# A change to a kernel

A Trainium2 kernel in Tile. Each change is traced through the code before it is run; then its result is given, and at the end why.

## The reference

~~~python
import numpy as np
import jax
import jax.numpy as jnp
def _softmax(x, axis=-1):
    return jax.nn.softmax(x, axis=axis)
def _gelu(x):
    return jax.nn.gelu(x, approximate=True)
def _silu(x):
    return jax.nn.silu(x)
def _sigmoid(x):
    return jax.nn.sigmoid(x)
def _layernorm(x, axis=-1, eps=1e-05):
    m = jnp.mean(x, axis=axis, keepdims=True)
    v = jnp.var(x, axis=axis, keepdims=True)
    return (x - m) / jnp.sqrt(v + eps)
def _scatter_add(tgt, idx, src, axis=0):
    return tgt.at[idx].add(src)
def _segment_sum(src, seg, n):
    return jax.ops.segment_sum(src, seg, n)
kernel_name = 'mk_seq_postln_d1_jaxref_r8_811099'
def setup_inputs(seed: int=0):
    np.random.seed(seed)
    _w = jnp.asarray
    def _L0_attn_setup():
        import jax, jax.numpy as jnp
        import numpy as np
        import math
        D_MODEL = 128
        N_HEAD = 16
        D_HEAD = D_MODEL // N_HEAD
        D_KMAP = 128
        B, L = (4, 512)
        def _fourier_kernel(x, proj_mat):
            p = jnp.einsum('blhd,dm->blhm', x, proj_mat) / math.sqrt(D_HEAD)
            return jnp.concatenate([jnp.cos(p), jnp.sin(p)], axis=-1) / math.sqrt(D_KMAP)
        key = jax.random.key(seed)
        ks = jax.random.split(key, 10)
        s = 1.0 / math.sqrt(D_MODEL)
        inp = {'x': jax.random.normal(ks[0], (B, L, D_MODEL), dtype=jnp.float32), 'proj_mat': jax.random.normal(ks[1], (D_HEAD, D_KMAP), dtype=jnp.float32), 'Wq': jax.random.uniform(ks[2], (D_MODEL, D_MODEL), minval=-s, maxval=s), 'bq': jax.random.uniform(ks[3], (D_MODEL,), minval=-s, maxval=s), 'Wk': jax.random.uniform(ks[4], (D_MODEL, D_MODEL), minval=-s, maxval=s), 'bk': jax.random.uniform(ks[5], (D_MODEL,), minval=-s, maxval=s), 'Wv': jax.random.uniform(ks[6], (D_MODEL, D_MODEL), minval=-s, maxval=s), 'bv': jax.random.uniform(ks[7], (D_MODEL,), minval=-s, maxval=s), 'Wo': jax.random.uniform(ks[8], (D_MODEL, D_MODEL), minval=-s, maxval=s), 'bo': jax.random.uniform(ks[9], (D_MODEL,), minval=-s, maxval=s)}
        return inp
    _L0_attn_in = _L0_attn_setup()
    def _L0_ffn_setup():
        import jax, jax.numpy as jnp
        import numpy as np
        B, S, D = (4, 256, 128)
        EXP = 4
        H = EXP * D
        E = 8
        TOP_K = 2
        key = jax.random.key(seed)
        ks = jax.random.split(key, 8)
        scale1 = 1.0 / np.sqrt(D)
        scale2 = 1.0 / np.sqrt(H)
        x = jax.random.normal(ks[0], (B, S, D), dtype=jnp.float32)
        W1 = jax.random.uniform(ks[1], (E, D, H), jnp.float32, -scale1, scale1)
        b1 = jax.random.uniform(ks[2], (E, H), jnp.float32, -scale1, scale1)
        W2 = jax.random.uniform(ks[3], (E, H, D), jnp.float32, -scale2, scale2)
        b2 = jax.random.uniform(ks[4], (E, D), jnp.float32, -scale2, scale2)
        Wr = jax.random.uniform(ks[5], (D, E), jnp.float32, -scale1, scale1)
        br = jax.random.uniform(ks[6], (E,), jnp.float32, -scale1, scale1)
        return {'input_emb': x, 'W1': W1, 'b1': b1, 'W2': W2, 'b2': b2, 'Wr': Wr, 'br': br}
    _L0_ffn_in = _L0_ffn_setup()
    _d = {'L0_attn_x': _L0_attn_in['x'], 'L0_attn_proj_mat': _L0_attn_in['proj_mat'], 'L0_attn_Wq': _L0_attn_in['Wq'], 'L0_attn_bq': _L0_attn_in['bq'], 'L0_attn_Wk': _L0_attn_in['Wk'], 'L0_attn_bk': _L0_attn_in['bk'], 'L0_attn_Wv': _L0_attn_in['Wv'], 'L0_attn_bv': _L0_attn_in['bv'], 'L0_attn_Wo': _L0_attn_in['Wo'], 'L0_attn_bo': _L0_attn_in['bo'], 'L0_ffn_W1': _L0_ffn_in['W1'], 'L0_ffn_b1': _L0_ffn_in['b1'], 'L0_ffn_W2': _L0_ffn_in['W2'], 'L0_ffn_b2': _L0_ffn_in['b2'], 'L0_ffn_Wr': _L0_ffn_in['Wr'], 'L0_ffn_br': _L0_ffn_in['br']}
    _x0 = _d['L0_attn_x']
    _d['L0_attn_x'] = jax.random.normal(jax.random.fold_in(jax.random.key(seed), 1), (8, 512, 128), dtype=_x0.dtype)
    del _x0
    return _d
def reference(L0_attn_x, L0_attn_proj_mat, L0_attn_Wq, L0_attn_bq, L0_attn_Wk, L0_attn_bk, L0_attn_Wv, L0_attn_bv, L0_attn_Wo, L0_attn_bo, L0_ffn_W1, L0_ffn_b1, L0_ffn_W2, L0_ffn_b2, L0_ffn_Wr, L0_ffn_br):
    def _L0_attn_ref(x, proj_mat, Wq, bq, Wk, bk, Wv, bv, Wo, bo):
        import jax, jax.numpy as jnp
        import numpy as np
        import math
        D_MODEL = 128
        N_HEAD = 16
        D_HEAD = D_MODEL // N_HEAD
        D_KMAP = 128
        B, L = (4, 512)
        def _fourier_kernel(x, proj_mat):
            p = jnp.einsum('blhd,dm->blhm', x, proj_mat) / math.sqrt(D_HEAD)
            return jnp.concatenate([jnp.cos(p), jnp.sin(p)], axis=-1) / math.sqrt(D_KMAP)
        Bv, Lv, _ = x.shape
        q = (x @ Wq.T + bq).reshape(Bv, Lv, N_HEAD, D_HEAD)
        k = (x @ Wk.T + bk).reshape(Bv, Lv, N_HEAD, D_HEAD)
        v = (x @ Wv.T + bv).reshape(Bv, Lv, N_HEAD, D_HEAD)
        q_prime = _fourier_kernel(q, proj_mat)
        k_prime = _fourier_kernel(k, proj_mat)
        kv = jnp.einsum('blhm,blhd->bhmd', k_prime, v)
        out = jnp.einsum('blhm,bhmd->blhd', q_prime, kv)
        out = out.reshape(Bv, Lv, D_MODEL)
        return out @ Wo.T + bo
    def _L0_ffn_ref(input_emb, W1, b1, W2, b2, Wr, br):
        import jax, jax.numpy as jnp
        import numpy as np
        B, S, D = (4, 256, 128)
        EXP = 4
        H = EXP * D
        E = 8
        TOP_K = 2
        logits = jnp.einsum('bsd,de->bse', input_emb, Wr) + br
        route_w = jax.nn.softmax(logits, axis=-1)
        _, topk_idx = jax.lax.top_k(route_w, TOP_K)
        mask = jax.nn.one_hot(topk_idx, E, dtype=route_w.dtype).sum(-2)
        routed = route_w * mask
        routed = routed / routed.sum(axis=-1, keepdims=True)
        h = jax.nn.relu(jnp.einsum('bsd,edh->ebsh', input_emb, W1) + b1[:, None, None, :])
        expert_out = jnp.einsum('ebsh,ehd->ebsd', h, W2) + b2[:, None, None, :]
        return jnp.einsum('bse,ebsd->bsd', routed, expert_out)
    x = L0_attn_x
    x = _layernorm(x + _L0_attn_ref(x, L0_attn_proj_mat, L0_attn_Wq, L0_attn_bq, L0_attn_Wk, L0_attn_bk, L0_attn_Wv, L0_attn_bv, L0_attn_Wo, L0_attn_bo), axis=-1)
    x = _layernorm(x + _L0_ffn_ref(x, L0_ffn_W1, L0_ffn_b1, L0_ffn_W2, L0_ffn_b2, L0_ffn_Wr, L0_ffn_br), axis=-1)
    return x
_drawn_inputs = setup_inputs
def setup_inputs(seed=0):
    import zlib
    import numpy as np
    out = dict(_drawn_inputs(seed))
    spreads = {}
    factors = {'L0_attn_bq': 3.339,
     'L0_attn_bk': 2.935,
     'L0_attn_bo': 7.401,
     'L0_ffn_b1': 3.505,
     'L0_ffn_b2': 3.053}
    for name, (base, spread) in spreads.items():
        noise = np.random.default_rng([zlib.crc32(name.encode()), seed]).standard_normal(out[name].shape)
        drawn = base * np.exp(spread * noise) if base else spread * noise
        out[name] = jnp.asarray(drawn.astype(out[name].dtype))
    for name, factor in factors.items():
        out[name] = (out[name] * factor).astype(out[name].dtype)
    return out
~~~

## The kernel

This version passes the check below. Parts that the changes do not touch are left out, as marked.

~~~python
import math
from contextlib import ExitStack
import concourse.bass as bass
import concourse.tile as tile
from concourse import mybir
from concourse.ap import dram_disjoint_views
from concourse.masks import make_identity
from concourse._compat import with_exitstack
F32 = mybir.dt.float32
I32 = mybir.dt.int32
BF16 = mybir.dt.bfloat16
AF = mybir.ActivationFunctionType
# ... lines 13 to 38 left out
):
    nc = tc.nc
    B, L, D = x.shape
    P = 128
    DH, M = proj.shape
    H = D // DH
    NC = L // P
    E, _, FF = W1.shape
# ... lines 47 to 49 left out
    NS = NC + NJ
    BANKS = 4
    class InOrder:
        def __init__(self, engine):
            self.engine = engine
        def __getattr__(self, op):
            def call(*args, **kwargs):
                ins = getattr(self.engine, op)(*args, **kwargs)
# ... lines 58 to 61 left out
    sp = InOrder(nc.sync)
    const = ctx.enter_context(tc.tile_pool(name="const", bufs=1))
    io = ctx.enter_context(tc.tile_pool(name="io", bufs=2))
# ... lines 65 to 71 stand in the diff
    ps_f = ctx.enter_context(tc.tile_pool(name="ps_f", bufs=1, space=bass.MemoryType.PSUM))
    ps_p = ctx.enter_context(tc.tile_pool(name="ps_p", bufs=1, space=bass.MemoryType.PSUM))
# ... lines 74 to 80 left out
    def load_x(b):
        t = io.tile([P, NC, D], F32, tag="x", name=f"x_{b}", bufs=3)
        sp.dma_start(out=t, in_=x[b].rearrange("(p c) d -> p c d", c=NC))
# ... lines 84 to 88 left out
    proj_s = slots.tile([P, D], F32, tag="og", name="proj_s", bufs=6)[0:DH, :]
    sp.dma_start(out=proj_s, in_=proj)
    NB = E * NF
    brow = slots.tile([P, D], F32, tag="og", name="brow", bufs=6)[0 : NB + 3, :]
    sp.dma_start(out=brow[NB + 1 : NB + 2, :], in_=bk.unsqueeze(0))
    sp.dma_start(out=brow[NB : NB + 1, :], in_=bq.unsqueeze(0))
# ... lines 95 to 117 left out
    dve.tensor_reduce(
        mask, ident.rearrange("p (g j d) -> p j g d", j=NJ, d=DH), AX.XY, ALU.add
    )
    pbd = keep.tile([P, NJ * M], F32, tag="acc", name="pbd")
    npbd = keep.tile([P, NJ * M], F32, tag="acc", name="npbd")
    once = const.tile([P, P], BF16, name="once")
    pool.memset(once, 1.0)
    up = const.tile([P, 1], BF16, name="up")
    pool.memset(up, ROUND / 32)
    down = const.tile([P, 1], BF16, name="down")
# ... lines 128 to 141 stand in the diff
    def split(eng, dst, src, left):
        eng.tensor_copy(dst[:, 0, :], src)
# ... lines 144 to 157 left out
    def v_parts():
        split(dve, parts, proj_s, rest)
        split2(dve, parts, rest)
    def p_sproj(bank):
        for n in range(3):
            mm(bank[:, 0:M], pick[:, n, :], parts[:, n, :], start=(n == 0), stop=(n == 2))
    def v_sproj(bank):
# ... lines 165 to 171 left out
    DY = D + 1
    zero = keep.tile([P, 7, DY], F32, tag="got", name="zero", bufs=3)
# ... lines 174 to 191 left out
    def v_wP():
# ... lines 193 to 198 left out
    bperm = slots.tile([P, D], F32, tag="og", name="bperm", bufs=6)
    def v_bperm():
# ... lines 201 to 207 left out
    def p_bcol(bank):
# ... lines 209 to 212 left out
    def v_bcol(bank):
# ... lines 214 to 217 left out
    def p_wo(bank):
        tr(bank[:, 0:D], wnat[:, 3, :], ident)
    def v_wo(bank):
# ... lines 221 to 235 left out
    load_x(1)
    WN = FF
    wcat = tc.dram_tile([E, P, WN + NF + D], F32, name="wcat")
    w2 = const.tile([P, E, NF * D], F32, name="w2")
    for e in range(E):
        sp.dma_start(out=wcat[e, :, 0:FF], in_=W1[e])
        sp.dma_start(
            out=w2[:, e, :].rearrange("p (c d) -> p c d", d=D),
            in_=W2[e].rearrange("(c p) d -> p c d", p=P),
        )
# ... lines 246 to 258 stand in the diff
        for k in range(2):
            pool.iota(
                row_of[:, m, k, :],
                pattern=[[2, NC]],
# ... lines 263 to 280 stand in the diff
    pool.affine_select(
        ltri, ones, pattern=[[1, P]], compare_op=ALU.is_gt, fill=0.0, base=0, channel_multiplier=-1
    )
    below = const.tile([P, E + 1, E], F32, name="below")
# ... lines 285 to 287 left out
    page0 = const.tile([P, len(GROUPS), E], F32, name="page0")
    for i in range(len(GROUPS)):
# ... lines 290 to 303 left out
    def v_nb1c():
        dve.tensor_scalar(nb1c, bcol[:, 0:NB], -1.0, None, ALU.mult)
    def store_nb1c():
# ... lines 307 to 310 left out
    plan = Plan(BANKS)
    banks = [ps_f.tile([P, 512], F32, tag=f"f{n}", name=f"bank_{n}") for n in range(BANKS)]
    banks += P4
    def stats(z, mv, chunks):
# ... lines 315 to 318 left out
    class Inverse:
        def __init__(self, name):
            self.name = name
        def tile(self, tag):
            return small.tile([P, NC], F32, tag=tag, name=f"{tag}_{self.name}", bufs=6)
        def power(self, mv):
# ... lines 325 to 329 left out
        def newton(self, eng):
# ... lines 331 to 396 left out
    def prepare_shift():
        last = seqs[0].t_p[0]
# ... lines 399 to 405 left out
        last = plan.add("DVE", 0.3, v_shift, kind="v_shift", due=12, after=[last], bank="shift", free="shift")
        done = []
        for r in range(E // NG):
# ... lines 409 to 413 left out
            last = t
# ... lines 415 to 417 left out
    wr_done, bcol_done, sproj_done = [], [], []
# ... lines 419 to 432 left out
    class Sequence:
# ... lines 434 to 440 left out
        def p_xT(self, bank):
# ... lines 442 to 444 left out
        def v_xT(self, bank, copy=act_copy):
# ... lines 446 to 458 left out
        def v_qk(self, i, bank, eng):
            t = seq.tile([P, L], F32, tag="qk", name=f"{'qk'[i]}T_{self.b}", bufs=2)
# ... lines 461 to 463 left out
            else:
                act.activation(t, bank, AF.Identity, bias=bqk[:, n : n + 1], scale=scale)
# ... lines 466 to 472 stand in the diff
            split2(eng, self.parts[i], self.qk[i])
        def store_parts(self, i):
            self.parts_d[i] = tc.dram_tile([2, 3, P // 2, L], BF16, name=f"{'qk'[i]}p_d{self.b}")
            for s in range(2):
                sp.dma_start(
                    out=self.parts_d[i][s].rearrange("m r n -> r m n"),
                    in_=self.parts[i][64 * s : 64 * s + 64, :, :],
                )
        def load_parts(self, i):
            t = seq.tile([P, 2 * NJ, L], BF16, tag="qk"[i] + "s", name=f"{'qk'[i]}s_{self.b}")
            self.rows_[i] = t
            src = self.parts_d[i].rearrange("s m (d t) n -> s (m d) (t n)", d=DH)
            for s in range(2):
                for n in range(3):
                    k = min(3, NK - 3 * n)
                    r0 = 64 * s + 24 * n
                    sp.dma_start(
                        out=t[r0 : r0 + 8 * k, :, :].rearrange("q t n -> q (t n)"),
                        in_=src[s, 0 : 8 * k],
                    )
        def p_v(self, n, bank):
# ... lines 494 to 498 left out
        def v_v(self, n, bank):
# ... lines 500 to 514 left out
        def p_phase(self, i, turned):
# ... lines 516 to 518 left out
            for t in (up, down):
                for g in range(NG):
                    r0 = 32 * g
# ... lines 522 to 529 left out
        def whole(self, i):
            return self.b == 0 and i < NC
# ... lines 532 to 588 left out
        def v_aT(self, bank, copy=act_copy):
# ... lines 590 to 714 left out
        def scatter(self, k, c):
            pool.indirect_dma_start(
                ys_views[self.g.i].pop(),
                bass.IndirectOffsetOnAxis(ap=self.slot[:, k, c : c + 1], axis=0),
                self.slots[:, k, c, :],
                None,
            )
# ... lines 722 to 742 left out
        def weigh(self, c):
# ... lines 744 to 748 left out
        def total(self, c):
# ... lines 750 to 755 left out
        def store(self):
            sp.dma_start(out=out[self.b].rearrange("(p c) d -> p c d", c=NC), in_=self.o)
        def prepare(self):
# ... lines 759 to 785 left out
            for n in range(2):
# ... lines 787 to 791 left out
                self.v_done.append(add(
                    "DVE", 0.72, lambda bank, n=n: self.v_v(n, bank), kind="v_v", due=due + 2.5,
                    after=[v] + wr_done, bank=("v", b, n), free=("v", b, n), ring=("xb", b, 2),
                ))
            self.t_q = add("PE", 1.0, lambda bank: self.p_qk(0, bank), kind="p_qk0", due=due + 4, after=[e] + sproj_done[:1], bank=("q", b))
            t = add(
                "ACT", 0.7, lambda bank: self.v_qk(0, bank, act), kind="v_qk0", other=("DVE", 0.75, lambda bank: self.v_qk(0, bank, dve)), due=due + 4.3,
                after=[self.t_q] + bcol_done,
                bank=("q", b), free=("q", b), ring=("qk", (b, 0), 2),
            )
            self.q_done = self.split(0, t, due + 4.5)
# ... lines 803 to 820 stand in the diff
            for i in range(NS):
# ... lines 822 to 830 stand in the diff
                if self.b == 0 and i == NC - 1:
                    plan.give("qk", (0, 1), [p])
                if turned:
                    a0 = add("DVE", 1.2, lambda s=s: s.v_abs(0), kind="v_abs", due=k + 0.1, after=[p], ring=("f", k, 2))
                    s0 = add("ACT", 1.03, lambda s=s: s.v_sin(1), kind="v_sin", due=k + 0.1, after=[p], ring=("f", k, 2))
                    a1 = add("DVE", 1.2, lambda s=s: s.v_abs(1), kind="v_abs", due=k + 0.1, after=[a0, s0])
                    s1 = add("ACT", 1.03, lambda s=s: s.v_sin(0), kind="v_sin", due=k + 0.1, after=[a0, s0])
                    free = [a1, s1]
                    plan.give("p", k, free)
                    sin, cos_after = s1, [a0, a1]
                    sins = [s0, s1]
                else:
                    r0 = add("ACT", 1.1, lambda s=s: s.v_round(0), kind="v_round", due=k + 0.05, after=[p], ring=("f", k, 2))
# ... lines 844 to 870 left out
        def finish(self):
            add, b = plan.add, self.b
            F = NS * (b + 1) + 1.5 - 6 * self.hurry
# ... lines 874 to 883 left out
            middle = add("POOL", 0.6, self.v_middle, kind="v_middle", due=F + 0.55, after=st)
            inv = Inverse(f"y{b}")
            y0 = add("POOL", 0.3, self.v_y0, kind="v_y0", due=F + 0.2, after=zs, ring=("y", b, 3))
            t = add("POOL", 1.3, lambda: inv.power(self.mv), kind="power", due=F + 0.5, after=st)
            t = add("POOL", 1.8, lambda: inv.newton(pool), kind="newton", due=F + 0.5, after=[t], other=("DVE", 0.8, lambda: inv.newton(dve)))
            newton = t
            ys = []
            for c in range(NC):
                ys.append(add(
# ... lines 893 to 899 stand in the diff
            t = add("POOL", 1.65, self.v_chosen, kind="v_chosen", due=F + 1.6, after=[self.r1, group.t_chosen])
            group.t_chosen = t
            t = add("PE", 0.25, self.p_rank, kind="p_rank", due=F + 1.7, after=[t], bank=("rank", b))
            t = add("DVE", 1.2, self.v_rank, kind="v_rank", due=F + 1.8, after=[t, group.t_lists], bank=("rank", b), free=("rank", b))
            sc = []
# ... lines 905 to 913 stand in the diff
                n += 1
            group.t_lists = t
            group.batch(self.m, t)
            W = F + 2.5 + 6 * self.hurry
            add("POOL", 3.3, self.v_weights, kind="v_weights", due=W, after=[self.r1])
            self.acc_done = add("SP", 0.4, self.v_acc, kind="v_acc", due=W + 0.2, after=ys, land=2.8)
            plan.give("z", b, ys + [middle])
            plan.give("y", b, [y1, self.acc_done] + sc, lag=2.8)
        def end(self, ready):
# ... lines 923 to 944 left out
            for c in range(NC):
                def apply(eng, c=c):
# ... lines 947 to 949 left out
                one_ = ("DVE", 0.35, dve) if final else ("POOL", 0.5, pool)
                outs.append(add(
                    *one_[:2], lambda f=apply, eng=one_[2]: f(eng), kind="apply_o", due=None, after=[t], ring=("o", b, 2),
                    other=("ACT", 0.5, lambda f=apply: f(act)),
# ... lines 954 to 956 left out
    class Step:
# ... lines 958 to 965 left out
        def p_phase(self):
# ... lines 967 to 971 left out
        def v_abs(self, n):
# ... lines 973 to 977 left out
        def v_sin(self, n):
# ... lines 979 to 995 left out
        def v_cos(self):
            f = self.f()
            act.activation(f[:, 1, :], f[:, 1, :], AF.Sin, bias=halfpi, scale=-TWO_PI)
        def p_products(self, cs, bank):
            self.s.products(self.i, cs, self.f(), bank)
    class Group:
        def __init__(self, i):
            self.i = i
# ... lines 1004 to 1010 stand in the diff
            self.order = self.tile([P, n, E + 1], "order")
            self.shift = self.tile([P, n * E + 1], "shift")
# ... lines 1013 to 1018 stand in the diff
            last = s + 1 == GROUPS[self.i]
            if s == 0:
                dve.tensor_copy(self.fills[:, 0, :], page0[:, self.i, :])
                dve.memset(self.shift[:, 0:1], 0.0)
            fill = self.fills[:, s + 1, :]
# ... lines 1024 to 1029 stand in the diff
            run_ = small.tile([P, E + 1, E], F32, tag="run", name=f"run_{self.i}_{s}")
            dve.tensor_tensor(
                run_, new.unsqueeze(1).to_broadcast([P, E + 1, E]), below, ALU.mult
# ... lines 1033 to 1048 left out
            t0, t1 = self.stretch(s)
# ... lines 1050 to 1071 left out
            dve.tensor_copy(self.page[:, t0:t1], page)
            yield
            n = full[self.i]
# ... lines 1075 to 1080 stand in the diff
                self.yg[k] = slots.tile([P, 4, DY], F32, tag="yg", name=f"yg_{self.i}_{k}", bufs=4)
            n = self.number(self.page, t, pages[self.i] - 1)
            sp.dma_start(
                out=self.yg[k][:, i, :],
                in_=ys_d[self.i].rearrange("(n p) d -> n p d", p=P)[bass.ds(n, 1)].rearrange(
# ... lines 1086 to 1088 left out
            self.rows[t] = self.yg[k][:, i, D:DY].bitcast(I32)
        def number(self, table, t, top, engine=mybir.EngineType.SP):
            return nc.values_load(
                table[0:1, t : t + 1],
                engines=[engine],
                min_val=0,
                max_val=top,
                skip_runtime_bounds_check_because="a count of pages or experts, bounded by the lists",
            )
# ... lines 1098 to 1104 left out
        def p_block(self, k, bank):
            for i in range(self.count(k)):
                tr(bank[:, ts(i)], self.yg[k][:, i, 0:D], ident)
        def v_block(self, k, bank, copy):
# ... lines 1109 to 1111 left out
        def p_hidden(self, t, bank):
# ... lines 1113 to 1119 left out
        def v_max(self, t, bank):
# ... lines 1121 to 1127 left out
        def p_answers(self, t, bank):
# ... lines 1129 to 1131 left out
        def v_answers(self, t, bank):
            self.og[t] = slots.tile([P, D], F32, tag="og", name=f"og_{self.i}_{t}", bufs=6)
            dve.tensor_tensor(self.og[t], bank[:, 0:D], self.w.pop(t)[:, WN + NF :], ALU.add)
        def scatter(self, t):
            pool.indirect_dma_start(
                res_views[self.i].pop(),
                bass.IndirectOffsetOnAxis(ap=self.rows.pop(t), axis=0),
                self.og.pop(t),
                None,
                bounds_check=rows[self.i] - 1,
                oob_is_err=False,
            )
        def batch(self, s, listed):
            t0, t1 = self.stretch(s)
            i, add = self.i, plan.add
            base = sum(NT[:i])
            for t in range(t0, t1):
                k, n = t // 4, (base + t) / 1000
                self.t_loads.setdefault(k, []).append(
                    add(
                        "SP", 0.85, lambda t=t: self.load(t), kind="load", off=n - 0.003,
                        after=[listed] + self.scatters, land=3.6, ring=("yg", (i, k), 4),
                    )
# ... lines 1155 to 1161 stand in the diff
                        "PE", 0.6, lambda bank, k=k: self.p_block(k, bank), kind="p_block", off=0.3,
                        after=self.t_loads[k], bank=("g", i, k), ring=("yT", (i, k), 2), spare=1,
                    )
                    self.t_yT[k] = add(
                        "DVE", 0.7, lambda bank, k=k: self.v_block(k, bank, dve.tensor_copy), kind="v_block",
                        other=("ACT", 0.62, lambda bank, k=k: self.v_block(k, bank, act_copy)), off=0.3,
                        after=[p], bank=("g", i, k), free=("g", i, k),
                    )
            done = {}
            for k in range(t0 // 4, (t1 + 3) // 4):
                for t in range(4 * k, min(4 * k + 4, t1)):
# ... lines 1173 to 1178 left out
                    m = add(
                        "DVE", 0.69, lambda bank, t=t: self.v_max(t, bank), kind="v_max", off=0.3,
                        after=[h], bank=key,
                    )
                    a = add(
                        "PE", 1.06, lambda bank, t=t: self.p_answers(t, bank), kind="p_answers", off=1.05,
                        after=[m], bank=key,
                    )
                    plan.give("hT", (i, t), [a])
                    o = add(
# ... lines 1189 to 1195 stand in the diff
                    done.setdefault(k, []).append((h, s_))
                plan.give("yT", (i, k), [h for h, _ in done[k]])
                plan.give("yg", (i, k), [x for _, x in done[k]])
        def stretch(self, s):
            t0 = max(0, 2 * NC * (s - 1))
            return t0, NT[self.i] if s + 1 == GROUPS[self.i] else 2 * NC * s
    def group_of(b):
        return all_groups[max(i for i, s in enumerate(gstart) if s <= b)]
# ... lines 1204 to 1217 stand in the diff
        if b == 0:
            shift_done = prepare_shift()
    for s in seqs:
        s.finish()
    for g in all_groups:
        for s in seqs:
            if s.g is g:
                s.end(g.answers)
# ... lines 1226 to 1235 left out
class Plan:
# ... lines 1237 to 1244 left out
    def add(
        self, engine, us, fn, due=None, off=0.5, after=(), bank=None, free=None, ring=None,
        spare=0, land=0.0, step=None, take=None, kind=None, at=0.0, other=None,
    ):
        if due is None:
            off += SHIFT.get(kind, 0)
        else:
            due += SHIFT.get(kind, 0)
        if other:
            other = (*other, SHIFT.get(kind + "_other", 0))
        t = Task(
            other=other, kind=kind, engine=engine, us=us, fn=fn, due=due, off=off, after=[a for a in after if a],
            bank=bank, free=free, ring=ring, spare=spare, land=land, step=step, at=at, n=len(self.tasks),
        )
        if take:
            t.ring = (take, step, 1)
        if ring and ring[:2] not in self.named:
            self.named[ring[:2]] = t
        self.tasks.append(t)
        return t
    def give(self, ring, key, tasks, lag=0.0):
        self.gives[(ring, key)] = (tasks, lag)
    def make(self):
# ... lines 1268 to 1274 left out
        free = [(0.0, n) for n in range(self.nbanks)]
# ... lines 1276 to 1299 left out
        while any(todo.values()):
            later = []
            for e, tasks in todo.items():
# ... lines 1303 to 1346 left out
                ):
                    extra = True
                    at = max(a.end for a in self.gives[("p", last_step)][0])
                    free += [(at + self.HOP, self.nbanks + n) for n in range(4)]
            later = [x for x in later if x > now + 1e-9]
            if not later:
                assert not any(todo.values()), [
                    (e, t[0].n, t[0].bank, t[0].ring) for e, t in todo.items() if t
                ]
                break
# ... lines 1357 to 1380 stand in the diff
    "L0_attn_x", "L0_attn_proj_mat", "L0_attn_Wq", "L0_attn_bq", "L0_attn_Wk", "L0_attn_bk",
    "L0_attn_Wv", "L0_attn_bv", "L0_attn_Wo", "L0_attn_bo", "L0_ffn_W1", "L0_ffn_b1",
# ... lines 1383 to 1385 left out
def kernel(**inputs):
# ... lines 1387 to 1393 left out
    for name in _INS:
        a = _np.ascontiguousarray(inputs[name])
        arrays[f"in_{name}_dram"] = a
        args.append(nc.dram_tensor(f"in_{name}_dram", a.shape, _mybir.dt.from_np(a.dtype), kind="ExternalInput").ap())
    for i, (shape, dtype) in enumerate(_OUTS):
        dt = _mybir.dt.from_np(_np.dtype(dtype))
        args.append(nc.dram_tensor(f"out_{i}_dram", shape, dt, kind="ExternalOutput").ap())
# ... lines 1401 to 1405 left out
~~~

## The check

Each version is built for the chip and then run in the instruction-level simulator with its race detector on. The run must end, and the outputs must be finite and agree with the reference within bounds. A version can fail by a data race, a semaphore race, a deadlock, NaN or inf, wrong values, a read of memory that it has not written, or a refusal by the build. The simulator fills memory that was never written with NaN and refuses most reads of bytes that still belong to an earlier tile. Tile gives a tile its slot at its first write; tiles of one tag take their slots in the order in which the code first writes them, while other ready work may be reordered; a deadlock over slots is found when the kernel is built.

## Change 1, to the kernel above

~~~diff
--- before.py
+++ after.py
@@ -65,7 +65,7 @@
     seq = ctx.enter_context(tc.tile_pool(name="seq", bufs=1))
     small = ctx.enter_context(tc.tile_pool(name="small", bufs=2))
     feat = ctx.enter_context(tc.tile_pool(name="feat", bufs=2))
-    wpool = ctx.enter_context(tc.tile_pool(name="wpool", bufs=7))
+    wpool = ctx.enter_context(tc.tile_pool(name="wpool", bufs=6))
     keep = ctx.enter_context(tc.tile_pool(name="keep", bufs=B))
     slots = ctx.enter_context(tc.tile_pool(name="slots", bufs=3))
     groups = ctx.enter_context(tc.tile_pool(name="groups", bufs=3))
@@ -128,14 +128,14 @@
     pool.memset(down, -ROUND / 32)
     PH = [ps_p.tile([P, 2, 512], F32, tag=f"p{n}", name=f"p_{n}") for n in range(2)]
     P4 = [PH[g // 2][:, g % 2, :] for g in range(NG)]
-    heads = const.tile([DH, P], F32, name="heads")
+    heads = slots.tile([P, D], F32, tag="og", name="heads", bufs=6)[0:DH, :]
     dve.tensor_copy(
         heads.rearrange("e (h d) -> e h d", d=DH),
         ident[0:DH, 0:DH].unsqueeze(1).to_broadcast([DH, H, DH]),
     )
     NK = 8
     parts = const.tile([DH, 3, M], BF16, name="parts")
-    rest = const.tile([DH, M], F32, name="rest")
+    rest = slots.tile([P, D], F32, tag="og", name="rest", bufs=6)[0:DH, :]
     pick = const.tile([DH, 3, P], BF16, name="pick")
     sproj = const.tile([P, M], BF16, name="sproj")
     nsproj = const.tile([P, M], BF16, name="nsproj")
@@ -246,13 +246,13 @@
     load_x(2)
     gstart = [sum(GROUPS[:i]) for i in range(len(GROUPS))]
     NT = [NC * 2 * n + E - 1 for n in GROUPS]
-    full = [NC * n for n in GROUPS]
-    pages = [f * (E - 1) + t for f, t in zip(full, NT)]
+    full = [NC * n + 1 for n in GROUPS]
+    pages = [f * (E - 1) + t + 1 for f, t in zip(full, NT)]
     assert L % P == 0
     ys_d = [tc.dram_tile([n * P, DY], F32, name=f"ys_{i}") for i, n in enumerate(pages)]
     rows = [2 * L * n for n in GROUPS]
     res_d = [tc.dram_tile([n, D], F32, name=f"res_{i}") for i, n in enumerate(rows)]
-    ys_views = [dram_disjoint_views(d, 2 * NC * n) for d, n in zip(ys_d, GROUPS)]
+    ys_views = [dram_disjoint_views(d, 2 * NC * n + E + 1) for d, n in zip(ys_d, GROUPS)]
     res_views = [dram_disjoint_views(d, n) for d, n in zip(res_d, NT)]
     row_of = const.tile([P, max(GROUPS), 2, NC], I32, name="row_of")
     for m in range(max(GROUPS)):
@@ -263,18 +263,6 @@
                 base=2 * L * m + k,
                 channel_multiplier=2 * NC,
             )
-    def clear(i, r0, k):
-        pool.dma_start(
-            out=ys_d[i][r0 : r0 + k * P, :].rearrange("(p k) d -> p k d", k=k),
-            in_=zero[:, 0:k, :],
-        )
-    clears = [
-        (i, P * (full[i] * e + t0), min(7, n - t0))
-        for i in range(len(GROUPS))
-        for e in range(E)
-        for n in [full[i] if e + 1 < E else NT[i]]
-        for t0 in range(0, n, 7)
-    ]
     ones = const.tile([P, P], BF16, name="ones")
     pool.memset(ones, 1.0)
     ltri = const.tile([P, P], BF16, name="ltri")
@@ -466,7 +454,7 @@
             self.qk[i] = t
         def v_split(self, i, eng):
             self.parts[i] = seq.tile(
-                [P, 3, L], BF16, tag="parts", name=f"{'qk'[i]}p_{self.b}", bufs=1
+                [P, 3, L], BF16, tag="parts", name=f"{'qk'[i]}p_{self.b}", bufs=2
             )
             split(eng, self.parts[i], self.qk[i], self.qk[i])
         def v_split2(self, i, eng):
@@ -803,18 +791,18 @@
         def split(self, i, t, due):
             add, b = plan.add, self.b
             t = add(
-                "POOL", 2.3, lambda: self.v_split(i, pool), kind="v_split", due=due, after=[t], ring=("parts", (b, i), 1),
+                "POOL", 1.9, lambda: self.v_split(i, pool), kind="v_split", due=due, after=[t], ring=("parts", (b, i), 2),
                 other=("DVE", 1.1, lambda: self.v_split(i, dve)),
             )
             t = add(
-                "POOL", 2.3, lambda: self.v_split2(i, pool), kind="v_split2", due=due, after=[t],
+                "POOL", 1.9, lambda: self.v_split2(i, pool), kind="v_split2", due=due, after=[t],
                 other=("DVE", 1.1, lambda: self.v_split2(i, dve)),
             )
             plan.give("qk", (b, i), [t])
-            s = add("SP", 0.8, lambda: self.store_parts(i), kind="store_parts", due=due, after=[t], land=2.6)
-            plan.give("parts", (b, i), [s], lag=2.6)
+            s = add("SP", 1.0, lambda: self.store_parts(i), kind="store_parts", due=due, after=[t], land=4.0)
+            plan.give("parts", (b, i), [s], lag=4.5)
             last = seqs[b - 1].t_p[NC - 1 if i else NS - 1] if b else None
-            return add("SP", 4.0, lambda: self.load_parts(i), kind="load_parts", due=due, after=[s, last] + sproj_done, land=4.5)
+            return add("SP", 2.3, lambda: self.load_parts(i), kind="load_parts", due=due, after=[s, last] + sproj_done, land=6)
         def steps(self):
             add = plan.add
             self.t_p, self.t_products = [], []
@@ -822,9 +810,9 @@
                 k = NS * self.b + i
                 turned = k in TURNED
                 s = Step(self, i, turned)
-                one_ = 1.14 if self.whole(i) else 0.65
+                one_ = 1.14 if self.whole(i) else 0.62
                 p = add(
-                    "PE", 2 * one_ + 0.2 if turned else one_, s.p_phase, kind="p_phase", due=k,
+                    "PE", 2 * one_ + (0.2 if self.whole(i) else 0.46) if turned else one_, s.p_phase, kind="p_phase", due=k,
                     after=[self.k_done if i < NC else self.q_done], take="p", step=k,
                 )
                 self.t_p.append(p)
@@ -893,7 +881,7 @@
                     "POOL", 0.5, lambda c=c: inv.apply(self.y, self.z, c, pool), kind="apply", due=F + 0.6, after=[t, y0],
                     other=("ACT", 0.5, lambda c=c: inv.apply(self.y, self.z, c, act)),
                 ))
-            y1 = add("SP", 0.4, self.v_y1, kind="v_y1", due=F + 2, after=ys, land=2.8)
+            y1 = add("SP", 0.4, self.v_y1, kind="v_y1", due=F + 2, after=ys, land=4.0)
             t = add("DVE", 1.58, lambda: self.v_route0(inv.rs), kind="v_route0", due=F + 0.9, after=[newton, middle])
             self.r1 = add("DVE", 1.3, self.v_route1, kind="v_route1", due=F + 1.5, after=[t])
             group = self.g
@@ -905,9 +893,16 @@
             for c in range(NC):
                 for k in range(2):
                     sc.append(
-                        add("POOL", 1.3, lambda k=k, c=c: self.scatter(k, c), kind="scatter", due=F + 2, after=[t, y1] + group.clears, land=3.0)
+                        add("POOL", 1.25, lambda k=k, c=c: self.scatter(k, c), kind="scatter", due=F + 2, after=[t, y1], land=3.0)
                     )
             group.scatters += sc
+            if self.m + 1 == GROUPS[group.i]:
+                for e in range(E):
+                    group.scatters.append(add(
+                        "SP", 0.85, lambda e=e: group.close(e, sp, mybir.EngineType.SP), kind="close",
+                        due=F + 1.9, after=[t], land=3.0,
+                        other=("ACT", 0.85, lambda e=e: group.close(e, act, mybir.EngineType.Activation)),
+                    ))
             n = 0
             for us in (0.9, 0.9, 0.6, 0.65):
                 t = add("DVE", us, self.v_list, kind="v_list", due=F + 2 + n / 10, after=[t])
@@ -1004,7 +999,7 @@
             self.members = []
             self.rows, self.yg, self.yT, self.w, self.w2, self.hT, self.og = {}, {}, {}, {}, {}, {}, {}
             self.t_chosen = self.t_lists = None
-            self.scatters, self.answers, self.clears = [], [], []
+            self.scatters, self.answers = [], []
             self.t_loads, self.t_yT = {}, {}
             n = GROUPS[i]
             self.fills = self.tile([P, n + 1, E], "fills")
@@ -1013,6 +1008,7 @@
             self.steps = self.tile([P, n, E], "steps")
             self.page = self.tile([P, NT[i]], "page_i", I32)
             self.expert = self.tile([P, NT[i]], "expert_i", I32)
+            self.free = self.tile([P, E], "free_i", I32)
         def tile(self, shape, tag, dtype=F32):
             return groups.tile(shape, dtype, tag=f"{tag}{self.i}", name=f"{tag}_{self.i}", bufs=1)
         def v_lists(self, s, free):
@@ -1024,6 +1020,8 @@
             half = 0.49609375
             dve.tensor_scalar(fill, free, 1.0 / P, half if last else -half, ALU.mult, ALU.add)
             dve.tensor_scalar(fill, fill, ROUND, ROUND, ALU.add, ALU.subtract)
+            if last:
+                dve.tensor_copy(self.free, free)
             new = small.tile([P, E], F32, tag="new", name=f"new_{self.i}_{s}")
             dve.tensor_tensor(new, fill, self.fills[:, s, :], ALU.subtract)
             yield
@@ -1075,6 +1073,17 @@
             dve.tensor_scalar(page, page, 1.0 / n, 0.5 - 0.5 / n, ALU.mult, ALU.subtract)
             dve.tensor_scalar(page, page, ROUND, ROUND, ALU.add, ALU.subtract)
             dve.tensor_scalar(self.expert[:, t0:t1], page, float(E - 1), None, ALU.min)
+        def close(self, e, engine, kind):
+            size = P * (8 if e + 1 == E else 1)
+            n = self.number(self.free, e, P * pages[self.i] - size, kind)
+            for r0 in range(0, size, 7 * P):
+                k = min(7 * P, size - r0) // P
+                engine.dma_start(
+                    out=ys_views[self.i].pop()[bass.ds(n + r0, k * P), :].rearrange(
+                        "(p k) d -> p k d", k=k
+                    ),
+                    in_=zero[:, 0:k, :],
+                )
         def load(self, t):
             k, i = t // 4, t % 4
             if k not in self.yg:
@@ -1155,7 +1164,7 @@
                 )
                 w = add(
                     "SP", 0.85, lambda t=t: self.weights(t), kind="weights", off=n, after=[listed, shift_done],
-                    land=4.3, ring=("w", (i, t), 7),
+                    land=4.3, ring=("w", (i, t), 6),
                 )
                 if t % 4 == 3 or t + 1 == NT[i]:
                     p = add(
@@ -1189,7 +1198,7 @@
                         "DVE", 0.28, lambda bank, t=t: self.v_answers(t, bank), kind="v_answers", off=0.2,
                         after=[a], bank=key, free=key, ring=("og", (i, t), 6),
                     )
-                    s_ = add("POOL", 1.3, lambda t=t: self.scatter(t), kind="scatter", off=0.2, after=[o], land=2.4)
+                    s_ = add("POOL", 1.25, lambda t=t: self.scatter(t), kind="scatter", off=0.2, after=[o], land=2.4)
                     plan.give("og", (i, t), [s_], lag=2.4)
                     plan.give("w", (i, t), [o])
                     self.answers.append(s_)
@@ -1204,14 +1213,6 @@
     all_groups = [Group(i) for i in range(len(GROUPS))]
     seqs = [Sequence(b) for b in range(B)]
     prepare_logits()
-    for n, (i, r0, k) in enumerate(clears):
-        all_groups[i].clears.append(
-            plan.add(
-                "POOL", 0.6, lambda i=i, r0=r0, k=k: clear(i, r0, k), kind=f"clear{i}",
-                due=0.3 * n + 8 * i, land=6, ring=("clear", n, 4),
-            )
-        )
-        plan.give("clear", n, [all_groups[i].clears[-1]], lag=6)
     for b, s in enumerate(seqs):
         s.prepare()
         s.steps()
@@ -1357,24 +1358,7 @@
             now = min(later)
 GROUPS = (6, 2)
 TURNED = frozenset(range(64))
-SHIFT = {
-    "apply": 10.85, "apply_o": -0.8, "apply_o_other": 5.4, "apply_other": -1.75, "clear0": -3.3,
-    "clear1": 10.7, "combine": 1.55, "fetch": -7.25, "load_parts": 2.35, "load_x": 5.1,
-    "newton": 0.3, "newton_o": 4.2, "newton_o_other": -15.7, "newton_other": 0.8, "p_answers":
-    -0.55, "p_bcol": 3.5, "p_block": 1.5, "p_hidden": 0.25, "p_kv": -1.3, "p_phase": -4.95,
-    "p_products": -1.65, "p_qk0": 0.25, "p_qk1": -3.25, "p_rank": -4.55, "p_shift": -2.7,
-    "p_sproj": -0.7, "p_v": 2.75, "p_wo": 2, "p_wr": 3.5, "p_xT": -0.65, "p_z": -12.7, "power":
-    -2.25, "power_o": 0.1, "scatter": -19.5, "stats": -4.8, "stats_o": -0.25, "store": 0.85,
-    "store_nb1c": 0.1, "store_parts": -1.75, "total": -9.3, "v_aT": 0.7, "v_aT_other": -0.15,
-    "v_abs": -7.85, "v_acc": -5.45, "v_answers": -3.4, "v_bcol": 4, "v_block": 0.15,
-    "v_block_other": 0.6, "v_bperm": -0.7, "v_chosen": -0.05, "v_cos": -10.7, "v_kv": -15.25,
-    "v_kvT": -0.35, "v_list": 27.85, "v_max": -14.4, "v_middle": -0.5, "v_nb1c": 0.8, "v_parts":
-    7.55, "v_qk0": -0.05, "v_qk0_other": -2.35, "v_qk1": -16.7, "v_rank": -1.15, "v_route0":
-    -5.1, "v_route1": 4.8, "v_rows": 0.3, "v_shift": 0.75, "v_sin": -6.8, "v_split": -1.55,
-    "v_split2": 0.9, "v_split2_other": -3.05, "v_split_other": 5.8, "v_sproj": 4.3, "v_v": 3.1,
-    "v_wP": -2.45, "v_weights": 1.35, "v_wo": -10.05, "v_wr": 0.45, "v_xT": -5.25, "v_xT_other":
-    -3.1, "v_y0": 4.55, "v_y1": -2.45, "v_z": 10.35, "weigh": 3.05,
-}
+SHIFT = {}
 def ts(i, size=128):
     return slice(i * size, (i + 1) * size)
 _INS = [
~~~

### Trace

Step 1. The hunks, in order.
- `wpool` goes from 7 to 6 bufs.
- `heads` and `rest` move from `const` to tag `og` (6 bufs), sliced `[0:DH, :]`.
- `full` gains 1 per group, `pages` gains 1 more, and `ys_views` gains E+1 views per group.
- `clear` and `clears` are deleted.
- Tag `parts` goes from 1 to 2 bufs, with plan ring 2.
- Several planner durations and lags change.
- The scatters lose `group.clears`. Eight `close` tasks are added at the last member of a group, on SP or ACT.
- `self.clears` is gone, `self.free` [P, E] I32 is new, and a `tensor_copy` writes it when `last`.
- `close` writes pages of `zero` at a register-held row.
- Ring `w` becomes 6, the loop over clears goes, and `SHIFT` becomes empty.

Step 2. Space, per partition. A `w` slot holds WN + NF + D = 512 + 4 + 128 = 644 floats if it matches `wcat`, 2576 B padded to 2592 B, so 2592 B are freed. `heads` and `rest` free 512 B each, 3616 B in all. The extra `parts` slot takes 3·512·2 = 3072 B, and the two `free_i` tiles take 32 B each. The sum falls by 480 B. The `og` slots are already [P, D] F32, so they do not grow. Space closes.

Step 3. Are there too many early `og` tiles? Printed are `proj_s`, `brow`, `heads`, `rest` and `bperm`, five against six slots. `rest` needs [DH, M] with M = 128 = D, so the shape is the same. `rest` is first written in `v_parts` and `heads` at once. None of them needs an `og_i_t` tile to finish. Lines 74 to 80 and 95 to 117 are left out and could hold further `og` tiles. The printed ones fit.

Step 4. Geometry of ys. Group 0 has n = 6: `full` = 25, NT = 55, `pages` = 25·7 + 55 + 1 = 231. Group 1 has n = 2: `full` = 9, NT = 23, `pages` = 63 + 23 + 1 = 87. One expert receives at most 512·6 = 3072 rows, or 24 pages. A close of one page from `free` ends by row 3200 of its stretch, exactly the 25 pages. It cannot enter the next expert, so the +1 serves this. For the last expert the close covers 8 pages: 175 + 24 + 8 = 207, below 231.

Step 5. Do the closes cover every unwritten row that a load reads? The group has 6144 pairs, 48 pages' worth. The sum of ceilings lies between 48 and 55, so up to 7 filler pages follow the last expert's own. With free = 128q + r, the ceil page ends at or before 128(q+1), and 7 more end at 128(q+8). The close reaches 128(q+8) + r. With r = 0 it reaches q+8 where only q+7 is needed. For e < 7 the close reaches past the end of the partial page. Both are covered.

Step 6. Loads of earlier stretches. For a member that is not last, the page count uses `-half`. A fraction k/128 − 0.496 rounds to zero up to k = 127 (0.992 − 0.496 = 0.496), so it is a floor. Those pages are complete before they are listed, and `load` has `after=[listed] + self.scatters`. The removed clears were not needed there. For the last member, +0.496 is a ceiling: k = 1 gives 0.504, which rounds to 1, and k = 0 gives 0.

Step 7. Expert from page with n = 25: page/25 − 0.5 + 0.02. For page 24 this is 0.48, which rounds to 0; for page 25 it is 0.52, which rounds to 1. The margin of 0.02 dwarfs the fp32 error of 1/25. `page0` is built in lines left out. Its values up to 175, or 175·128 as rows, are exact even in bf16.

Step 8. View count. Before: 2·NC·n = 48 for the scatters. Closes: seven experts pop one each, and the last has size 1024, with r0 = 0 (k = 7) and r0 = 896 (k = 1), two pops. That is 9 = E + 1. Group 1: 16 + 9 = 25. No pop meets an empty list.

Step 9. Are the accesses by separate views really disjoint? Scatters of expert e write rows below `free[e]`, and closes write from `free[e]` up. The last expert's two DMAs cover [n, n+896) and [n+896, n+1024). Nothing overlaps. Early loads read full pages below `free`. Loads of the last stretch come after the closes in the plan, since the closes are appended to `group.scatters` before `group.batch`.

Step 10. Bounds and operands. `number(..., P * pages - size, kind)` bounds n. The largest row touched is n + 1024 ≤ P·pages. The offset comes from an I32 table converted by `tensor_copy` from exact integers below 2^24, and the queues are SP and ACT, which may issue plain copies. `zero[:, 0:k, :]` has 7 pages, k ≤ 7, and both sides are F32, so there is no cast.

Step 11. Who writes `self.free` before `close` reads it? The close has `after=[t]` with t the `v_rank` task, while the copy stands in `v_lists` before its first `yield`. If that chunk ran only in the first `v_list`, the closes (due F+1.9 against F+2) could be emitted first and read an unwritten tile. The body of `v_rank` is left out. The printed hint is that `v_rank` waits for `group.t_lists`, the previous member's finished lists, which suits a `v_rank` that starts the generator. The last printed chunk has three ops for 0.65, while the first `v_list` costs 0.9 for what would be a three-op chunk. The hint favours a start inside `v_rank`, but it is no proof.

Step 12. `zero` lives in tag `got`, 3 bufs, and is now read until the closes of group 1. Formerly it was released after the clears. Could fetched `got` tiles of group 0 wait for it in a cycle? Slots come from a free pool, so a third `got` tile can take the slot of the first once that one is consumed. Consuming it does not need a later SP instruction by any printed line. The cost is one slot fewer, not a cycle, unless hidden lines tie a consumer behind a fetch on one queue. Bodies and ring of the fetch are left out.

Step 13. `parts`: `bufs=2` matches the ring `("parts", (b, i), 2)`. The store reads parts before the give, and tile dependencies order the rest. `w`: ring 6 matches the pool's 6, as long as the tile call, left out, has no other `bufs`. The durations, lags and empty `SHIFT` alter the plan: the emission order, the engine of a task with an `other`, and the bank a task gets; `SHIFT.get(kind, 0)` tolerates the missing keys. `close` gives SP a task with an `other` on ACT, and `add` takes the tuple in general form.

Step 14. Remnants of the clears: the loop, the function, the list, the attribute and the `after` are all removed together. No printed line still names them.

Step 15. Weighing. No certain fault was found. The riskiest new access is the register load of `self.free` in `close`. It is closed by the `tensor_copy(self.free, free)` ahead of the first `yield`, if `v_rank` advances the generator. After that comes the long hold of `zero` in tag `got`, which could deadlock. Row arithmetic, view counts and space all fit exactly, so a pass is forecast, with an unwritten read or a slot deadlock as the alternatives.

Verdict before the run: it passes the check (chance of passing: 66 in 100).

### Result

The version passed the check.

## Why change 1 passed

A near version produced NaN or inf:

~~~text
NonfiniteError: ys_0_207 has 4515 nan elements, 27.34375%
~~~

From that version to this one (the hunks that bear on the fault; 11 others are left out):

~~~diff
--- before.py
+++ after.py
@@ -247,11 +247,11 @@
     gstart = [sum(GROUPS[:i]) for i in range(len(GROUPS))]
     NT = [NC * 2 * n + E - 1 for n in GROUPS]
-    full = [NC * n for n in GROUPS]
-    pages = [f * (E - 1) + t for f, t in zip(full, NT)]
+    full = [NC * n + 1 for n in GROUPS]
+    pages = [f * (E - 1) + t + 1 for f, t in zip(full, NT)]
     assert L % P == 0
     ys_d = [tc.dram_tile([n * P, DY], F32, name=f"ys_{i}") for i, n in enumerate(pages)]
     rows = [2 * L * n for n in GROUPS]
     res_d = [tc.dram_tile([n, D], F32, name=f"res_{i}") for i, n in enumerate(rows)]
-    ys_views = [dram_disjoint_views(d, 2 * NC * n) for d, n in zip(ys_d, GROUPS)]
+    ys_views = [dram_disjoint_views(d, 2 * NC * n + E + 1) for d, n in zip(ys_d, GROUPS)]
     res_views = [dram_disjoint_views(d, n) for d, n in zip(res_d, NT)]
     row_of = const.tile([P, max(GROUPS), 2, NC], I32, name="row_of")
@@ -264,16 +264,4 @@
                 channel_multiplier=2 * NC,
             )
-    def clear(i, r0, k):
-        pool.dma_start(
-            out=ys_d[i][r0 : r0 + k * P, :].rearrange("(p k) d -> p k d", k=k),
-            in_=zero[:, 0:k, :],
-        )
-    clears = [
-        (i, P * (full[i] * e + t0), min(7, n - t0))
-        for i in range(len(GROUPS))
-        for e in range(E)
-        for n in [full[i] if e + 1 < E else NT[i]]
-        for t0 in range(0, n, 7)
-    ]
     ones = const.tile([P, P], BF16, name="ones")
     pool.memset(ones, 1.0)
@@ -906,7 +894,14 @@
                 for k in range(2):
                     sc.append(
-                        add("POOL", 1.3, lambda k=k, c=c: self.scatter(k, c), kind="scatter", due=F + 2, after=[t, y1] + group.clears, land=3.0)
+                        add("POOL", 1.25, lambda k=k, c=c: self.scatter(k, c), kind="scatter", due=F + 2, after=[t, y1], land=3.0)
                     )
             group.scatters += sc
+            if self.m + 1 == GROUPS[group.i]:
+                for e in range(E):
+                    group.scatters.append(add(
+                        "SP", 0.85, lambda e=e: group.close(e, sp, mybir.EngineType.SP), kind="close",
+                        due=F + 1.9, after=[t], land=3.0,
+                        other=("ACT", 0.85, lambda e=e: group.close(e, act, mybir.EngineType.Activation)),
+                    ))
             n = 0
             for us in (0.9, 0.9, 0.6, 0.65):
@@ -1014,4 +1009,5 @@
             self.page = self.tile([P, NT[i]], "page_i", I32)
             self.expert = self.tile([P, NT[i]], "expert_i", I32)
+            self.free = self.tile([P, E], "free_i", I32)
         def tile(self, shape, tag, dtype=F32):
             return groups.tile(shape, dtype, tag=f"{tag}{self.i}", name=f"{tag}_{self.i}", bufs=1)
@@ -1025,4 +1021,6 @@
             dve.tensor_scalar(fill, free, 1.0 / P, half if last else -half, ALU.mult, ALU.add)
             dve.tensor_scalar(fill, fill, ROUND, ROUND, ALU.add, ALU.subtract)
+            if last:
+                dve.tensor_copy(self.free, free)
             new = small.tile([P, E], F32, tag="new", name=f"new_{self.i}_{s}")
             dve.tensor_tensor(new, fill, self.fills[:, s, :], ALU.subtract)
@@ -1076,4 +1074,15 @@
             dve.tensor_scalar(page, page, ROUND, ROUND, ALU.add, ALU.subtract)
             dve.tensor_scalar(self.expert[:, t0:t1], page, float(E - 1), None, ALU.min)
+        def close(self, e, engine, kind):
+            size = P * (8 if e + 1 == E else 1)
+            n = self.number(self.free, e, P * pages[self.i] - size, kind)
+            for r0 in range(0, size, 7 * P):
+                k = min(7 * P, size - r0) // P
+                engine.dma_start(
+                    out=ys_views[self.i].pop()[bass.ds(n + r0, k * P), :].rearrange(
+                        "(p k) d -> p k d", k=k
+                    ),
+                    in_=zero[:, 0:k, :],
+                )
         def load(self, t):
             k, i = t // 4, t % 4
@@ -1205,12 +1214,4 @@
     seqs = [Sequence(b) for b in range(B)]
     prepare_logits()
-    for n, (i, r0, k) in enumerate(clears[:0]):
-        all_groups[i].clears.append(
-            plan.add(
-                "POOL", 0.6, lambda i=i, r0=r0, k=k: clear(i, r0, k), kind=f"clear{i}",
-                due=0.3 * n + 8 * i, land=6, ring=("clear", n, 4),
-            )
-        )
-        plan.give("clear", n, [all_groups[i].clears[-1]], lag=6)
     for b, s in enumerate(seqs):
         s.prepare()
~~~

The riskiest place is the tail of each expert's list in `ys_d`. Scatters write only rows below `free[e]`, while `load` reads whole pages of 128 rows, the last one rounded up.

The near version loops over `clears[:0]`, so it issues no clear and has no `close`. Its message gives 4515 NaN elements, 27.34375%. A page holds 128·129 = 16512 elements, and 4515 = 35·129, so 35 rows of one page were never written. The message names neither the reading instruction nor the expert. The reader is likely `load`, at a partly filled last page.

This version writes rows of the tile `zero` from `free[e]` upward: 128 rows for each of the first seven experts, and 1024 for the last, which likely also takes the up to seven filler pages. `full = [NC * n + 1 for n in GROUPS]` keeps a close inside its own expert: 3072 + 128 = 3200 = 25·128. `dve.tensor_copy(self.free, free)` supplies the start row. Appending each close to `group.scatters` before `group.batch` puts the last member's loads after it in the plan. The earlier passing kernel was protected by the full loop over `clears` and by `after=[t, y1] + group.clears`.

The deciding rule, that memory never written holds NaN, is the checker's; the extent to be cleared comes from the code.

On a chip. No chip run of this version is shown, and a pass in the simulator leaves that open.

The trace in hindsight. Step 5 decided it: the close covers both the partial page and seven filler pages. The counts hold on recount: 231 and 87 pages, 57 and 25 views, 480 B saved.

Step 11 rested on the left-out `v_rank` body and a guess from planner durations. The pass shows that no close read an unwritten `free` in the built order. Step 12 rested on left-out fetch code; the build found no slot cycle through `zero`. Step 3 could not count hidden `og` tiles, step 7 assumed `page0`, and step 5 assumed where the filler pages sit. The result found no fault in these, but it does not print those lines.

To carry over. When a blanket clear of a scatter target is replaced by clearing only the tails, check that the zeroed rows cover every row which the page-sized loads read beyond the fill, filler pages included, and stay clear of the next region.
